# A change to a kernel

A Trainium2 kernel in raw Bass. Each change is traced through the code before it is run; then its result is given, and at the end why.

## The inputs

From the reference program:

~~~python
kernel_name = 'mk_decoder_postln_d1_seqx_r8_82f4a5'
~~~

The reference program's inputs, by name, type and shape:

~~~text
x: float32 [16, 64, 512]
ctx_4096: float32 [16, 64, 512]
pos_BxS2: int32 [16, 64]
mask_BxSxS2_ik0: int32 [16, 64, 64]
L0_attn_Wq: float32 [512, 512]
L0_attn_Wk: float32 [512, 128]
L0_attn_Wv: float32 [512, 128]
L0_attn_Wo: float32 [512, 512]
L0_xattn_Wq: float32 [512, 4096]
L0_xattn_Wk: float32 [512, 1024]
L0_xattn_Wv: float32 [512, 1024]
L0_xattn_Wo: float32 [4096, 512]
L0_ffn_weight: float32 [512, 512]
L0_ffn_bias: float32 [512]
L0_ffn_centroids: float32 [64, 512]
L0_ffn_assignments: int32 [512]
~~~

## The kernel

This version passes the check below. Parts that the changes do not touch are left out, as marked.

~~~python
from contextlib import ExitStack
import concourse.bass as bass
from concourse import mybir
F32 = mybir.dt.float32
F32R = mybir.dt.float32r
I32 = mybir.dt.int32
ALU = mybir.AluOpType
ACT = mybir.ActivationFunctionType
AX = mybir.AxisListType
P = 128
B, S, E = 16, 64, 512
T = B * S // P
EC = E // P
H1, G1, D1 = 32, 8, 16
KV1 = G1 * D1
SCALE1 = 1.0 / D1 ** 0.5
NEG1 = -1e38
H2, G2, D2 = 32, 8, 128
HG = H2 // G2
SCALE2 = 1.0 / D2 ** 0.5
NEG2 = -1e9 * D2 ** 0.5
UN = 4
U = G2 * UN
NC = 64
THRESHOLD, INV_TEMPERATURE = 0.01, 10.0
EPS = 1e-5
def bcast(ap, axis, n):
    v = ap.unsqueeze(axis)
    shape = list(v.shape)
    shape[axis] = n
    return v.broadcast_to(shape)
def decoder_layer(nc, x, ctx_in, pos, mask, w1q, w1k, w1v, w1o, w2q, w2k, w2v, w2o,
                  fw, fbias, fcent, fassign, c_ident, c_causal, c_rope1, c_rope2, out):
    stack = ExitStack()
    with stack:
        def sb(name, n, dt=F32, p=P):
            return stack.enter_context(nc.sbuf_tensor(name, [p, n], dt))
        def sem(name):
            return stack.enter_context(nc.semaphore(name))
# ... lines 40 to 47 left out
        class Carver:
            def __init__(self, arena, at):
                self.arena, self.at = arena, at
            def take(self, n):
                v = self.arena[:, self.at:self.at + n]
                self.at += n
                return v
        def parts(carver, n):
            return [carver.take(n), carver.take(n)]
        def cut(ap, **kw):
            names = list(kw)
            return ap.rearrange(f"p ({' '.join(names)}) -> p {' '.join(names)}", **kw)
        r = Carver(arena_r, 0)
        xT = [cut(v, c=EC, n=B * S) for v in parts(r, EC * B * S)]
        r1, r2, r3 = (Carver(arena_r, r.at) for _ in range(3))
        f = Carver(arena_f, 0)
        raw = f.take(5120)
        res = cut(f.take(T * E), t=T, n=E)
        cs = cut(f.take(T * P), t=T, n=P)
        f1, f2, f3 = (Carver(arena_f, f.at) for _ in range(3))
        w1 = [cut(v, c=EC, n=E + 2 * KV1) for v in parts(r1, EC * (E + 2 * KV1))]
        w1out = [cut(v, c=HG, n=E) for v in parts(r1, HG * E)]
        xt = [cut(v, c=EC, n=P) for v in parts(r1, EC * P)]
        stack_q = cut(r1.take(H1 * 64), h=H1, r=64)
        stack_k = cut(r1.take(G1 * 128), g=G1, r=128)
        qT1 = cut(r1.take(16 * P), b=2, j=16, q=S)
        kT1 = cut(r1.take(G1 * P), g=G1, n=P)
        vpad = [cut(v, b=2, n=640) for v in parts(r1, 2 * 640)]
        pT1 = [cut(v, b=2, j=4, a=2, n=P) for v in parts(r1, G1 * 2 * P)]
        at1 = [cut(v, a=4, b=2, q=S) for v in parts(r1, 4 * P)]
        x_st = f1.take(E)
        t1q, t2q = f1.take(E), f1.take(E)
        t1k, t2k = f1.take(KV1), f1.take(KV1)
        sc1 = [f1.take(512), f1.take(512)]
        p1 = [f1.take(512) for _ in range(4)]
        x1n = f1.take(E)
        v_raw, v_sw = f1.take(KV1), f1.take(KV1)
        w1_raw = cut(raw[:, 0:EC * (E + 2 * KV1)], c=EC, n=E + 2 * KV1)
        w1out_raw = cut(raw[:, EC * (E + 2 * KV1):5120], c=HG, n=E)
        cT = [cut(v, c=EC, n=B * S) for v in parts(r2, EC * B * S)]
        r3.at = r2.at
        w2q_s = [cut(v, c=EC, n=HG * D2) for v in parts(r2, EC * HG * D2)]
        w2kv_s = [cut(v, c=EC, n=2 * D2) for v in parts(r2, EC * 2 * D2)]
        w2o_s = [cut(v, h=HG, n=E) for v in parts(r2, HG * E)]
        qT2 = [cut(v, b=4, h=HG, q=S) for v in parts(r2, HG * 2 * P)]
        kT2 = parts(r2, 2 * P)
        v2 = [[cut(v, i=2, n=D2) for v in parts(r2, 2 * D2)] for _ in range(2)]
        pT2 = [cut(v, i=2, n=2 * P) for v in parts(r2, 4 * P)]
        at2 = [cut(v, h=HG, n=2 * P) for v in parts(r2, HG * 2 * P)]
        ctx_raw = cut(f2.take(T * E), t=T, n=E)
        sc2 = [f2.take(512) for _ in range(UN)]
        f2b = Carver(arena_f, f.at)
        u1q = [f2b.take(512), f2b.take(512)]
        u2q = [f2b.take(512), f2b.take(512)]
        u1k, u2k = f2b.take(256), f2b.take(256)
        p2 = f2b.take(512)
        w2q_raw = cut(raw[:, 0:2048], c=EC, n=512)
        w2kv_raw = cut(raw[:, 2048:3072], c=EC, n=256)
        w2o_raw = cut(raw[:, 3072:5120], h=HG, n=E)
        fwT = [cut(v, c=EC, n=E) for v in parts(r3, EC * E)]
        fcT = [cut(v, c=EC, n=NC) for v in parts(r3, EC * NC)]
        masked = [f3.take(E), f3.take(E)]
        y_out = [f3.take(E), f3.take(E)]
        fw_raw = cut(raw[:, 0:2048], c=EC, n=E)
        fc_raw = raw[0:NC, 2048:2560]
# ... lines 113 to 129 left out
        banks = [stack.enter_context(nc.psum_tensor(f"bank{i}", [P, 512], F32)) for i in range(8)]
# ... lines 131 to 133 left out
        d_pos, d_cs = sem("d_pos"), sem("d_cs")
        d_mask, d_ctx, d_v = sem("d_mask"), sem("d_ctx"), sem("d_v")
        d_w2q, d_w2kv, d_w2o = sem("d_w2q"), sem("d_w2kv"), sem("d_w2o")
        d_fw, d_fc, d_out = sem("d_fw"), sem("d_fc"), [sem("d_out0"), sem("d_out1")]
        s_w1h, s_w1l, s_init, s_dinit = sem("s_w1h"), sem("s_w1l"), sem("s_init"), sem("s_dinit")
        s_w1oh, s_w1ol = sem("s_w1oh"), sem("s_w1ol")
        s_gate = sem("s_gate")
# ... lines 141 to 143 left out
        s_qh, s_ql, s_kh, s_kl = sem("s_qh"), sem("s_ql"), sem("s_kh"), sem("s_kl")
        s_vr, s_vh, s_vl = sem("s_vr"), sem("s_vh"), sem("s_vl")
        s_qk, s_qke = sem("s_qk"), sem("s_qke")
        s_s, s_cp, s_mx, s_sub = sem("s_s"), sem("s_cp"), sem("s_mx"), sem("s_sub")
        s_ex, s_sum, s_rc, s_pn = sem("s_ex"), sem("s_sum"), sem("s_rc"), sem("s_pn")
        s_pt, s_ph, s_pl = sem("s_pt"), sem("s_ph"), sem("s_pl")
        s_pv, s_ah, s_al, s_wo = sem("s_pv"), sem("s_ah"), sem("s_al"), sem("s_wo")
        s_res, s_ln, s_lp, s_x1n = sem("s_res"), sem("s_ln"), sem("s_lp"), sem("s_x1n")
        s_x1c, s_x1T, s_x1h, s_x1l = sem("s_x1c"), sem("s_x1T"), sem("s_x1h"), sem("s_x1l")
# ... lines 153 to 159 left out
        c_pv, c_ah, c_al, c_wo, c_acc = (sem(n) for n in ("c_pv", "c_ah", "c_al", "c_wo", "c_acc"))
        f_wT, f_wh, f_wl, f_st, f_var, f_pow, f_xn, f_hit = (
            sem(n) for n in ("f_wT", "f_wh", "f_wl", "f_st", "f_var", "f_pow", "f_xn", "f_hit"))
        f_sel, f_m, f_r = sem("f_sel"), sem("f_m"), sem("f_r")
        f_xT, f_xh, f_xl, f_dots, f_dense, f_dn = (
            sem(n) for n in ("f_xT", "f_xh", "f_xl", "f_dots", "f_dense", "f_dn"))
        f_v, f_p, f_cnt, f_rs, f_ex, f_y, f_g = (sem(n) for n in ("f_v", "f_p", "f_cnt", "f_rs", "f_ex", "f_y", "f_g"))
        PASSES = ((0, 0), (0, 1), (1, 0))
        def stages(u):
            return (u >= 1, u >= 2) if isinstance(u, int) else (True, True)
        def tile_stages(i):
            return (i < T, i + 1 < T, i >= 1, i >= 2) if isinstance(i, int) else (True,) * 4
        def halves(part, b):
            for h in range(2):
                rows = slice(S * h, S * h + S)
                yield (part[rows, b].rearrange("p (j x) -> p j x", x=160)[:, :, D1 * h:D1 * h + D1],
                       (v_raw if b == h else v_sw)[rows].rearrange("p (j two d) -> p j two d", two=2, d=D1)[:, :, h, :])
        def f32(ap):
            return ap.bitcast(F32)
        block = stack.enter_context(nc.Block())
        @block.sync
        def _(sp):
            def load_x(t):
                sp.dma_start(x_st, x[bass.ds(t * P, P), :]).then_inc(d_x, 16)
            sp.dma_start(x_st, x[0:P, :]).then_inc(d_x, 16)
            sp.dma_start(ident[:], c_ident).then_inc(d_const, 16)
            sp.dma_start(causal[:], c_causal).then_inc(d_const, 16)
            sp.dma_start(rope1[:], c_rope1).then_inc(d_const, 16)
            for w, at, n in ((w1q, 0, E), (w1k, E, KV1), (w1v, E + KV1, KV1)):
                sp.dma_start(w1_raw[:, :, at:at + n], w.rearrange("(c p) n -> p c n", p=P)).then_inc(d_w1, 16)
            w1o_v = w1o.rearrange("(g h d) n -> g d h n", g=G1, h=HG)
            for g in range(G1):
                sp.dma_start(w1out_raw[D1 * g:D1 * g + D1, :, :], w1o_v[g]).then_inc(d_w1o, 16)
            sp.dma_start(res, x.rearrange("(t p) n -> p t n", p=P)).then_inc(d_res, 16)
            sp.dma_start(pos_i[:], pos).then_inc(d_pos, 16)
            for i in range(2):
                sp.dma_start(mask_i[S * i:S * i + S, :].rearrange("q (b k) -> q b k", b=B),
                             mask.rearrange("b q k -> q b k")).then_inc(d_mask, 16)
            def next_x(t):
                sp.wait_ge(s_xT, t)
                load_x(t)
            def swap_v(t, first):
                sp.wait_ge(s_vr, t + 1)
                if not first:
                    sp.wait_ge(s_vl, t)
                for i in range(2):
                    sp.dma_start(v_sw[S * i:S * i + S, :], v_raw[S - S * i:2 * S - S * i, :]).then_inc(d_v, 16)
            next_x(1)
            swap_v(0, True)
            next_x(2)
            with sp.Fori(1, T - 2) as t:
                swap_v(t, False)
                next_x(t + 2)
            swap_v(T - 2, False)
            swap_v(T - 1, False)
            sp.wait_ge(s_x1l, T)
            sp.wait_ge(s_x1c, T)
            sp.dma_start(ctx_raw, ctx_in.rearrange("(t p) n -> p t n", p=P)).then_inc(d_ctx, 16)
            wq_v = w2q.rearrange("(c p) n -> p c n", p=P)
            wk_v = w2k.rearrange("(c p) n -> p c n", p=P)
            wv_v = w2v.rearrange("(c p) n -> p c n", p=P)
            def load_q(g):
                sp.dma_start(w2q_raw, wq_v[:, :, bass.ds(g * HG * D2, HG * D2)]).then_inc(d_w2q, 16)
            def load_kv(g):
                sp.dma_start(w2kv_raw[:, :, 0:D2], wk_v[:, :, bass.ds(g * D2, D2)]).then_inc(d_w2kv, 16)
                sp.dma_start(w2kv_raw[:, :, D2:2 * D2], wv_v[:, :, bass.ds(g * D2, D2)]).then_inc(d_w2kv, 16)
            def load_o(g):
                sp.dma_start(w2o_raw, w2o[bass.ds(g * HG * D2, HG * D2), :].rearrange("(h p) n -> p h n", p=P)
                             ).then_inc(d_w2o, 16)
# ... lines 229 to 252 left out
        def _(pe):
            def product(bank, lhs, rhs, chunks, inc=None):
                for c in range(chunks):
                    for n, (a, b) in enumerate(PASSES):
                        mm = pe.matmul(bank, lhs(a, c), rhs(b, c), start=(c == 0 and n == 0),
                                       stop=(c == chunks - 1 and n == 2))
                return mm
            TX, BQ, BKV, TR, SB, BO = banks[0], banks[1], banks[2], banks[3:5], banks[5:7], banks[7]
            def a_stage(t):
                pe.wait_ge(d_x, 16 * (t + 1))
                for c in range(EC):
                    mm = pe.transpose(BQ[:, c * P:(c + 1) * P], x_st[:, c * P:(c + 1) * P], ident[:])
                mm.then_inc(s_xT, 1)
            def b_stage(t, first):
                pe.wait_ge(s_xl, t + 1)
                for c in range(EC):
                    if first:
                        pe.wait_ge(s_w1l, c + 1)
                    for n, (a, b) in enumerate(PASSES):
                        mm = pe.matmul(BQ[:], xt[a][:, c, :], w1[b][:, c, 0:E], start=(c == 0 and n == 0),
                                       stop=(c == EC - 1 and n == 2))
                mm.then_inc(s_q, 1)
            def kv_stage(t):
                product(BKV[:, 0:2 * KV1], lambda a, c: xt[a][:, c, :],
                        lambda b, c: w1[b][:, c, E:E + 2 * KV1], EC).then_inc(s_kv, 1)
            def pt_stage(v, u):
                if u < 2:
                    pe.wait_ge(s_qke, 6 * v + 5 + u)
                else:
                    pe.wait_ge(s_pl, 4 * v + u - 1)
                pe.wait_ge(s_pn, 4 * v + u + 1)
                for i in range(4):
                    mm = pe.transpose(TR[u % 2][:, i * P:(i + 1) * P], p1[u][:, i * P:(i + 1) * P], ident[:])
                mm.then_inc(s_pt, 1)
            def pv_stage(v, half_, first):
                if half_ == 0:
                    pe.wait_ge(s_vl, v + 1)
                    if not first:
                        pe.wait_ge(s_al, v)
                pe.wait_ge(s_pl, 4 * v + 2 * half_ + 2)
                for j in range(2 * half_, 2 * half_ + 2):
                    for n, (a, k) in enumerate(PASSES):
                        for b in range(2):
                            mm = pe.matmul(BO[:, 2 * P * b:2 * P * (b + 1)], vpad[a][:, b, j * P:(j + 1) * P],
                                           pT1[k][:, b, j, :, :].rearrange("p a n -> p (a n)"),
                                           start=(j == 0 and n == 0 and b == 0), stop=(j == 3 and n == 2),
                                           skip_group_check=True)
                if half_ == 1:
                    mm.then_inc(s_pv, 1)
            def qk_stage(t, first):
                pe.wait_ge(s_ql, t + 1)
# ... lines 304 to 316 left out
            def wo_stage(v, first):
                pe.wait_ge(s_al, v + 1)
                if not first:
                    pe.wait_ge(s_res, v)
                else:
                    pe.wait_ge(s_w1ol, 1)
                product(TX[:], lambda a, c: at1[a][:, c, :, :].rearrange("p b q -> p (b q)"),
                        lambda b, c: w1out[b][:, 2 * (c % 2) + c // 2, :], 4).then_inc(s_wo, 1)
            def s_stage(t, units, first):
                for u in units:
                    if u % 2 == 0:
                        pe.wait_ge(s_qke, 6 * t + 3 + 3 * (u // 2))
                    if u >= 2 or not first:
                        pe.wait_ge(s_cp, 4 * t + u - 1)
                    rows = slice(S * (u % 2), S * (u % 2) + S)
                    for i in range(4):
                        g = 4 * (u // 2) + i
                        for b in range(2):
                            mm = pe.matmul(SB[u % 2][:, (4 * b + i) * S:(4 * b + i + 1) * S],
                                           qT1[rows, b, 2 * g:2 * g + 2, :].rearrange("p j q -> p (j q)"),
                                           kT1[rows, g, b * S:(b + 1) * S], start=True, stop=True)
                    mm.then_inc(s_s, 1)
            def x1_stage(w, i):
                pe.wait_ge(s_x1n, w + 1)
                if i is not None:
                    pe.wait_ge(s_rk, i + 1)
                    pe.wait_ge(s_vr, i + 1)
                for c in range(EC):
                    mm = pe.transpose(BKV[:, c * P:(c + 1) * P], x1n[:, c * P:(c + 1) * P], ident[:])
                mm.then_inc(s_x1T, 1)
            def tile_steps(i):
                new, following, old, oldest = tile_stages(i)
                v, w = i - 1, i - 2
                start = not old
                if new:
                    b_stage(i, start)
                    if oldest:
                        pe.wait_ge(s_res, i - 1)
                    kv_stage(i)
                if old:
                    pt_stage(v, 0)
                    pt_stage(v, 1)
                    pv_stage(v, 0, not oldest)
                    pt_stage(v, 2)
                    pt_stage(v, 3)
                    pv_stage(v, 1, not oldest)
                if following:
                    pe.wait_ge(s_rq, i + 1)
                    a_stage(i + 1)
                if new:
                    qk_stage(i, start)
                    s_stage(i, (0, 1), start)
                if oldest:
                    x1_stage(w, i if new else None)
                if old:
                    wo_stage(v, not oldest)
                if new:
                    s_stage(i, (2, 3), start)
            pe.wait_ge(d_const, 48)
# ... lines 376 to 386 left out
            CT = banks[0:4]
# ... lines 388 to 395 left out
            def q_proj(u, c, i, first):
                if not first:
                    pe.wait_ge(c_rq, 2 * u + i - 1)
                tok = slice((2 * c + i) * P, (2 * c + i + 1) * P)
                product(BQ2[i][:], lambda a, e: xT[a][:, e, tok], lambda b, e: w2q_s[b][:, e, :], EC
                        ).then_inc(c_q, 1)
            def kv_proj(u, c, i, first):
                if i == 0 and not first:
                    pe.wait_ge(c_rk, u)
                    pe.wait_ge(c_vl, u)
                tok = slice((2 * c + i) * P, (2 * c + i + 1) * P)
                mm = product(BKV2[:, 256 * i:256 * i + 256], lambda a, e: cT[a][:, e, tok],
                             lambda b, e: w2kv_s[b][:, e, :], EC)
                if i == 1:
                    mm.then_inc(c_kv, 1)
            def p_turn(v):
                pe.wait_ge(c_trl, 3 * v + 2)
                pe.wait_ge(c_pn, v + 1)
                for i in range(2):
                    for h in range(2):
                        mm = pe.transpose(TR2[0][:, (2 * i + h) * P:(2 * i + h + 1) * P],
                                          p2[:, (2 * h + i) * P:(2 * h + i + 1) * P], ident[:])
                mm.then_inc(c_pt, 1)
# ... lines 419 to 440 left out
            def k_turn(u):
                pe.wait_ge(c_trl, 3 * u + 1)
                pe.wait_ge(c_ks, u + 1)
                for i in range(2):
                    mm = pe.transpose(TR2[1][:, i * P:(i + 1) * P], u1k[:, i * P:(i + 1) * P], ident[:])
                mm.then_inc(c_tr, 1)
            def out_proj(i, heads):
                for h in heads:
                    for n, (a, b) in enumerate(PASSES):
                        mm = pe.matmul(BO2[i][:], at2[a][:, h, i * P:(i + 1) * P], w2o_s[b][:, h, :],
                                       start=(h == 0 and n == 0), stop=(h == HG - 1 and n == 2))
                if heads[-1] == HG - 1:
                    mm.then_inc(c_wo, 1)
# ... lines 454 to 464 left out
            def slot(u, g, c):
# ... lines 466 to 481 left out
                if old:
                    pe.wait_ge(c_al, 2 * v + 2)
                    pe.wait_ge(c_wol, 4 * (g if c > 0 else g - 1) + 4)
                    out_proj(0, range(HG // 2))
                k_turn(u)
# ... lines 487 to 498 left out
            WT = (banks[0], banks[1], banks[2], banks[4])
# ... lines 500 to 514 left out
            def x3_turn(t):
                pe.wait_ge(f_xn, t + 1)
                if t < 2:
                    pe.wait_ge(f_wl, t + 2)
                else:
                    pe.wait_ge(f_xl, t - 1)
                for c in range(EC):
                    mm = pe.transpose(banks[1 + t % 2][:, c * P:(c + 1) * P], res[:, t, c * P:(c + 1) * P], ident[:])
                mm.then_inc(f_xT, 1)
            def cluster_dots(t):
                pe.wait_ge(f_xl, t + 1)
                product(banks[5][:, t * NC:(t + 1) * NC], lambda a, c: xT[a][:, c, t * P:(t + 1) * P],
                        lambda b, c: fcT[b][:, c, :], EC).then_inc(f_dots, 1)
            DB = (banks[3], banks[4], banks[6], banks[7], banks[1], banks[2])
            def dense(t):
                if t >= len(DB):
                    pe.wait_ge(f_dn, t - len(DB) + 1)
                product(DB[t % len(DB)][:], lambda a, c: xT[a][:, c, t * P:(t + 1) * P],
                        lambda b, c: fwT[b][:, c, :], EC).then_inc(f_dense, 1)
# ... lines 534 to 542 left out
            for t in range(2):
                cluster_dots(t)
            for t in range(2, 6):
                x3_turn(t + 2)
                cluster_dots(t)
            dense(0)
            cluster_dots(6)
            cluster_dots(7)
            dense(1)
            pe.wait_ge(c_acc, 2 * U)
            dense(2)
            pe.wait_ge(f_hit, 1)
            pe.wait_ge(s_dinit, 4)
            pe.matmul(banks[0][0:NC, 0:P], any_hit, ones[:], start=True, stop=True).then_inc(f_cnt, 1)
            dense(3)
            pe.wait_ge(f_rs, 1)
            pe.matmul(banks[0][:], cluster_hit[0:NC, :], onehot, start=True, stop=True).then_inc(f_cnt, 1)
            for t in range(4, T):
                dense(t)
        @block.scalar
        def _(act):
            def copy(dst, src, done):
                act.activation(dst, src, ACT.Copy).then_inc(done, 1)
            def x_high(t):
                act.wait_ge(s_xT, t + 1)
                copy(xt[0], banks[1][:].rearrange("p (c n) -> p c n", c=EC), s_xh)
            x_high(0)
            act.wait_ge(d_w1, 48)
            for c in range(EC):
                copy(w1[0][:, c, :], w1_raw[:, c, :], s_w1h)
            def p_high(v, u, first):
                act.wait_ge(s_pt, 4 * v + u + 1)
                if u == 0 and not first:
                    act.wait_ge(s_pv, v)
                copy(pT1[0][:, :, 2 * (u // 2):2 * (u // 2) + 2, u % 2, :],
                     banks[3 + u % 2][:].rearrange("p (b j n) -> p b j n", b=2, j=2), s_ph)
            def at_high(v, first):
                act.wait_ge(s_pv, v + 1)
                if not first:
                    act.wait_ge(s_wo, v)
                copy(at1[0], banks[7][:].rearrange("p (b a q) -> p a b q", b=2, a=4), s_ah)
            def expo(v, u):
                act.wait_ge(s_sub, 4 * v + u + 1)
                act.activation(p1[u], p1[u], ACT.Exp, scale=SCALE1).then_inc(s_ex, 1)
            def tile_steps(i):
                new, following, old, oldest = tile_stages(i)
                v, w = i - 1, i - 2
                if old:
                    expo(v, 2)
                    expo(v, 3)
                    p_high(v, 0, not oldest)
                    p_high(v, 1, not oldest)
                if new:
                    act.wait_ge(s_kv, i + 1)
                    if old:
                        act.wait_ge(s_vl, i)
                    copy(v_raw, banks[2][:, KV1:2 * KV1], s_vr)
                    act.wait_ge(s_qs, i + 1)
                    if old:
                        act.wait_ge(s_qk, 6 * i)
                    copy(stack_q.rearrange("p h (a b d) -> p h a b d", a=2, b=2)[:, :, 0],
                         bcast(t1q.rearrange("p (h d) -> p h d", h=H1), 2, 2), s_qh)
                    act.wait_ge(s_ks, i + 1)
                    copy(stack_k.rearrange("p g (a b d) -> p g a b d", a=4, b=2)[:, :, :, 0],
                         bcast(t1k.rearrange("p (g d) -> p g d", g=G1), 2, 4), s_kh)
                if old:
                    p_high(v, 2, not oldest)
                    p_high(v, 3, not oldest)
                if old:
                    at_high(v, not oldest)
                if new:
                    act.wait_ge(d_v, 32 * (i + 1))
                    for b in range(2):
                        for h, (dst, src) in enumerate(halves(vpad[0], b)):
                            ins = act.activation(dst, src, ACT.Copy)
                    ins.then_inc(s_vh, 1)
                if following:
                    x_high(i + 1)
                if new:
                    n_q = n_k = 0
                    if old:
                        act.wait_ge(s_s, 4 * i)
                    for j, kind in enumerate("qqkqqk"):
                        act.wait_ge(s_qk, 6 * i + j + 1)
                        src = banks[3 + j % 2][:].rearrange("p (g n) -> p g n", g=4)
                        if kind == "q":
                            copy(qT1[:, :, 4 * n_q:4 * n_q + 4, :].rearrange("p b j q -> p j b q"),
                                 src.rearrange("p g (b q) -> p g b q", b=2), s_qke)
                            n_q += 1
                        else:
                            copy(kT1[:, 4 * n_k:4 * n_k + 4, :], src, s_qke)
                            n_k += 1
                if oldest:
                    act.wait_ge(s_x1n, w + 1)
                    copy(res[:, bass.ds(w, 1), :].rearrange("p t n -> p (t n)"), x1n, s_x1c)
                    x1_high(w)
                if new:
                    expo(i, 0)
                    expo(i, 1)
            def x1_high(w):
                act.wait_ge(s_x1T, w + 1)
                copy(xT[0][:, :, bass.ds(w * P, P)], banks[2][:].rearrange("p (c n) -> p c n", c=EC), s_x1h)
            act.wait_ge(s_init, 3)
            act.wait_ge(d_res, 16)
            tile_steps(0)
            act.wait_ge(d_w1o, 16 * G1)
            copy(w1out[0], w1out_raw, s_w1oh)
            tile_steps(1)
            with act.Fori(2, T - 1) as t:
# ... lines 652 to 655 left out
            act.wait_ge(s_x1n, w + 1)
            copy(res[:, w, :], x1n, s_x1c)
            x1_high(w)
            act.wait_ge(s_x1l, T)
            for t in range(T):
                act.wait_ge(c_xT, t + 1)
                copy(cT[0][:, :, t * P:(t + 1) * P], banks[t % 4][:].rearrange("p (c n) -> p c n", c=EC), c_xh)
            def wq_high(g, c):
                act.wait_ge(d_w2q, 16 * (g + 1))
                copy(w2q_s[0][:, c, :], w2q_raw[:, c, :], c_wqh)
            def wkv_high(g, i):
                act.wait_ge(d_w2kv, 32 * (g + 1))
                copy(w2kv_s[0][:, 2 * i:2 * i + 2, :], w2kv_raw[:, 2 * i:2 * i + 2, :], c_wkh)
            def wo_high(g, h):
                act.wait_ge(d_w2o, 16 * (g + 1))
                copy(w2o_s[0][:, h, :], w2o_raw[:, h, :], c_woh)
            def turn_high(u, n):
                act.wait_ge(c_tr, 3 * u + n + 1)
                if n < 2:
                    copy(qT2[0][:, 2 * n:2 * n + 2].rearrange("p b h q -> p h b q"),
                         cut(banks[4 - n][:], h=HG, b=2, q=S), c_trh)
                else:
                    copy(kT2[0], banks[4][:, 0:2 * P], c_trh)
            def at2_high(v, s):
                act.wait_ge(c_pv, 2 * v + s + 1)
                copy(at2[0].rearrange("p h (i s q) -> p s i h q", i=2, s=2)[:, s],
                     banks[6 + s][:].rearrange("p (i h q) -> p i h q", i=2, h=HG), c_ah)
# ... lines 683 to 736 left out
            def fw_high(c):
                act.wait_ge(f_wT, c + 1)
                copy(fwT[0][:, c, :], banks[(0, 1, 2, 4)[c]][:], f_wh)
            def x3_high(t):
                act.wait_ge(f_xT, t + 1)
                copy(xT[0][:, :, t * P:(t + 1) * P], banks[1 + t % 2][:].rearrange("p (c n) -> p c n", c=EC), f_xh)
            fw_high(0)
            fw_high(1)
            act.wait_ge(c_pt, v + 1)
            act.wait_ge(c_pv, 2 * v)
            copy(pT2[0], banks[3][:].rearrange("p (i n) -> p i n", i=2), c_ph)
            fw_high(2)
            fw_high(3)
            act.wait_ge(f_wT, EC + 1)
            copy(fcT[0], banks[0][:, 0:EC * NC].rearrange("p (c n) -> p c n", c=EC), f_wh)
            act.wait_ge(c_wo, 2 * v)
            at2_high(v, 0)
            at2_high(v, 1)
            for t in range(T):
                x3_high(t)
            act.wait_ge(f_v, 5)
            act.activation(dots, dots, ACT.Exp, scale=INV_TEMPERATURE).then_inc(f_ex, 1)
        @block.gpsimd
        def _(pool):
            pool.memset(f32(vpad[0]), 0.0).then_inc(s_init, 1)
            pool.memset(f32(vpad[1]), 0.0).then_inc(s_init, 1)
            pool.memset(half[:], -0.5).then_inc(s_init, 1)
            pool.memset(half8, -0.5).then_inc(s_dinit, 1)
            pool.memset(ones[:], 1.0).then_inc(s_dinit, 1)
            for i in range(2):
                pool.memset(sc1[i], NEG1).then_inc(s_dinit, 1)
            pool.wait_ge(d_pos, 16)
            for t in range(T):
                pool.indirect_dma_start(cs[:, t, :], None, c_rope2,
                                        bass.IndirectOffsetOnAxis(ap=pos_i[:, t:t + 1], axis=0)).then_inc(d_cs, 16)
            def sub(v, u, first):
                pool.wait_ge(s_mx, 4 * v + u + 1)
                if not first:
                    pool.wait_ge(s_pt, 4 * v + u - 3)
                pool.tensor_tensor(cut(p1[u], b=8, k=S), cut(sc1[u % 2], b=8, k=S), bcast(mx1[u], 2, S),
                                   ALU.subtract).then_inc(s_sub, 1)
            def norm(v, u):
                pool.wait_ge(s_rc, 4 * v + u + 1)
                pool.tensor_tensor(cut(p1[u], b=8, k=S), cut(p1[u], b=8, k=S), bcast(sm1[u], 2, S),
                                   ALU.mult).then_inc(s_pn, 1)
            def root1(w):
                pool.wait_ge(s_ln, 3 * w + 3)
                pool.tensor_tensor(rstd, mv[:, 1:2], half, ALU.pow).then_inc(s_lp, 1)
            def tile_steps(i):
                new, following, old, oldest = tile_stages(i)
                v, w = i - 1, i - 2
                if old:
                    norm(v, 0)
                    sub(v, 2, not oldest)
                    norm(v, 1)
                    sub(v, 3, not oldest)
                if new:
                    pool.wait_ge(s_rq, i + 1)
                    pool.tensor_tensor(t1q, t1q, t2q, ALU.add).then_inc(s_qs, 1)
                if old:
                    norm(v, 2)
                    norm(v, 3)
                if new:
                    pool.wait_ge(s_rk, i + 1)
                    pool.tensor_tensor(t1k, t1k, t2k, ALU.add).then_inc(s_ks, 1)
                    pool.wait_ge(s_kh, i + 1)
                    sk = stack_k.rearrange("p g (a b d) -> p g a b d", a=4, b=2)
                    pool.tensor_tensor(sk[:, :, :, 1], bcast(t1k.rearrange("p (g d) -> p g d", g=G1), 2, 4),
                                       f32(sk[:, :, :, 0]), ALU.subtract).then_inc(s_kl, 1)
                if oldest:
                    root1(w)
                if new:
                    sub(i, 0, not old)
                    sub(i, 1, not old)
            pool.wait_ge(s_init, 3)
            tile_steps(0)
            tile_steps(1)
            with pool.Fori(2, T - 1) as t:
                tile_steps(t)
            tile_steps(T - 1)
            tile_steps(T)
            root1(T - 1)
            pool.wait_ge(s_x1l, T)
            for i in range(UN):
                pool.memset(sc2[i], NEG2).then_inc(c_init, 1)
            def sum_q(u, i):
                pool.wait_ge(c_rq, 2 * u + i + 1)
                pool.tensor_tensor(u1q[i], u1q[i], u2q[i], ALU.add).then_inc(c_qs, 1)
            def wq_low(g, c):
                pool.wait_ge(c_wqh, 4 * g + c + 1)
                pool.tensor_tensor(w2q_s[1][:, c, :], w2q_raw[:, c, :], f32(w2q_s[0][:, c, :]),
                                   ALU.subtract).then_inc(c_wql, 1)
            def wkv_low(g, i):
                cs_ = slice(2 * i, 2 * i + 2)
                pool.wait_ge(c_wkh, 2 * g + i + 1)
                pool.tensor_tensor(w2kv_s[1][:, cs_, :], w2kv_raw[:, cs_, :], f32(w2kv_s[0][:, cs_, :]),
                                   ALU.subtract).then_inc(c_wkl, 1)
            def wo_low(g, h):
                pool.wait_ge(c_woh, 4 * g + h + 1)
                pool.tensor_tensor(w2o_s[1][:, h, :], w2o_raw[:, h, :], f32(w2o_s[0][:, h, :]),
                                   ALU.subtract).then_inc(c_wol, 1)
            def softmax_steps(v, c, before):
                pool.wait_ge(c_mx, v + 1)
                if before:
                    pool.wait_ge(c_pt, v)
                pool.tensor_tensor(cut(p2, b=8, k=S), cut(sc2[c], b=8, k=S), bcast(mx2, 2, S),
                                   ALU.subtract).then_inc(c_sub, 1)
                pool.wait_ge(c_rc, v + 1)
                pool.tensor_tensor(cut(p2, b=8, k=S), cut(p2, b=8, k=S), bcast(sm2, 2, S),
                                   ALU.mult).then_inc(c_pn, 1)
# ... lines 847 to 878 left out
            def root(t, n):
                pool.wait_ge(f_var, n + 1)
                pool.tensor_tensor(rstd8[:, t:t + 1], var8[:, t:t + 1], half8[:, 0:1], ALU.pow).then_inc(f_pow, 1)
# ... lines 882 to 897 left out
        def _(dve):
            def low(dst, src, high, done):
                dve.tensor_tensor(dst, src, f32(high), ALU.subtract).then_inc(done, 1)
            def hold():
                dve.sem_inc(s_gate, 1)
            def x_low(t):
                dve.wait_ge(s_xh, t + 1)
                low(xt[1], banks[1][:].rearrange("p (c n) -> p c n", c=EC), xt[0], s_xl)
            def rope_q(t, first):
                q = banks[1][:].rearrange("p (h d) -> p h d", h=H1)
                t1, t2 = (v.rearrange("p (h d) -> p h d", h=H1) for v in (t1q, t2q))
                dve.wait_ge(s_q, t + 1)
                if not first:
                    dve.wait_ge(s_ql, t)
                dve.tensor_tensor(t1, q, bcast(rope1[:, 0:D1], 1, H1), ALU.mult)
                sin = bcast(rope1[:, D1:D1 + 8], 1, H1)
                dve.scalar_tensor_tensor(t2[:, :, 0:D1:2], q[:, :, 1:D1:2], -1.0, sin, ALU.mult, ALU.mult)
                dve.tensor_tensor(t2[:, :, 1:D1:2], q[:, :, 0:D1:2], sin, ALU.mult).then_inc(s_rq, 1)
            def rope_k(t, first):
                k = banks[2][:, 0:KV1].rearrange("p (h d) -> p h d", h=G1)
                t1, t2 = (v.rearrange("p (h d) -> p h d", h=G1) for v in (t1k, t2k))
                dve.wait_ge(s_kv, t + 1)
                dve.wait_ge(s_vr, t + 1)
                if not first:
                    dve.wait_ge(s_kl, t)
                dve.tensor_tensor(t1, k, bcast(rope1[:, 0:D1], 1, G1), ALU.mult)
                sin = bcast(rope1[:, D1:D1 + 8], 1, G1)
                dve.scalar_tensor_tensor(t2[:, :, 0:D1:2], k[:, :, 1:D1:2], -1.0, sin, ALU.mult, ALU.mult)
                dve.tensor_tensor(t2[:, :, 1:D1:2], k[:, :, 0:D1:2], sin, ALU.mult).then_inc(s_rk, 1)
            def p_low(v, u):
                dve.wait_ge(s_ph, 4 * v + u + 1)
                js = slice(2 * (u // 2), 2 * (u // 2) + 2)
                low(pT1[1][:, :, js, u % 2, :], banks[3 + u % 2][:].rearrange("p (b j n) -> p b j n", b=2, j=2),
                    pT1[0][:, :, js, u % 2, :], s_pl)
            def q_low(t):
                dve.wait_ge(s_qh, t + 1)
                sq = stack_q.rearrange("p h (a b d) -> p h a b d", a=2, b=2)
                low(sq[:, :, 1], bcast(t1q.rearrange("p (h d) -> p h d", h=H1), 2, 2), sq[:, :, 0], s_ql)
            def at_low(v):
                dve.wait_ge(s_ah, v + 1)
                low(at1[1], banks[7][:].rearrange("p (b a q) -> p a b q", b=2, a=4), at1[0], s_al)
            def v_low(t):
                dve.wait_ge(s_vh, t + 1)
                for b in range(2):
                    for (dst, src), (high, _) in zip(halves(vpad[1], b), halves(vpad[0], b)):
                        ins = dve.tensor_tensor(dst, src, f32(high), ALU.subtract)
                ins.then_inc(s_vl, 1)
            def residual(v):
                return res[:, bass.ds(v, 1), :].rearrange("p t n -> p (t n)")
            def add1(v):
                dve.wait_ge(s_wo, v + 1)
                dve.tensor_tensor(residual(v), banks[0][:], residual(v), ALU.add).then_inc(s_res, 1)
            def stats1(w):
                dve.wait_ge(s_res, w + 1)
                hold()
                dve.bn_stats(st6, residual(w)).then_inc(s_ln, 1)
            def moments1(w):
                dve.wait_ge(s_ln, 3 * w + 1)
                hold()
                dve.bn_aggr(mv, st6).then_inc(s_ln, 1)
                dve.wait_ge(s_ln, 3 * w + 2)
                dve.tensor_scalar(mv[:, 1:2], mv[:, 1:2], EPS, None, ALU.add).then_inc(s_ln, 1)
            def norm1(w):
                dve.wait_ge(s_lp, w + 1)
                dve.tensor_scalar(x1n, residual(w), mv[:, 0:1], rstd, ALU.subtract, ALU.mult).then_inc(s_x1n, 1)
            def x1_low(w):
                dve.wait_ge(s_x1h, w + 1)
                low(xT[1][:, :, bass.ds(w * P, P)], banks[2][:].rearrange("p (c n) -> p c n", c=EC),
                    xT[0][:, :, bass.ds(w * P, P)], s_x1l)
            def masked_max(v, u, first):
                dve.wait_ge(s_s, 4 * v + u + 1)
                if u >= 2 or not first:
                    dve.wait_ge(s_sub, 4 * v + u - 1)
                sc = cut(sc1[u % 2], b=8, k=S)
                hold()
                dve.copy_predicated(sc, bcast(causal[:], 1, 8), cut(banks[5 + u % 2][:], b=8, k=S)).then_inc(s_cp, 1)
                dve.wait_ge(s_cp, 4 * v + u + 1)
                dve.tensor_reduce(mx1[u], sc, AX.X, ALU.max).then_inc(s_mx, 1)
            def total(v, u):
                dve.wait_ge(s_ex, 4 * v + u + 1)
                dve.tensor_reduce(sm1[u], cut(p1[u], b=8, k=S), AX.X, ALU.add).then_inc(s_sum, 1)
                dve.wait_ge(s_sum, 4 * v + u + 1)
                dve.reciprocal(sm1[u], sm1[u]).then_inc(s_rc, 1)
            def tile_steps(i):
                new, following, old, oldest = tile_stages(i)
                v, w = i - 1, i - 2
                if old:
                    masked_max(v, 2, not oldest)
                    total(v, 1)
                    masked_max(v, 3, not oldest)
                if new:
                    rope_q(i, not old)
                    rope_k(i, not old)
                if old:
                    total(v, 2)
                    p_low(v, 0)
                    total(v, 3)
                    p_low(v, 1)
                if new:
                    q_low(i)
                if old:
                    p_low(v, 2)
                    p_low(v, 3)
                    at_low(v)
                if new:
                    v_low(i)
                if oldest:
                    stats1(w)
                if following:
                    x_low(i + 1)
                if oldest:
                    moments1(w)
                    norm1(w)
                if new:
                    masked_max(i, 0, not old)
                    masked_max(i, 1, not old)
                if oldest:
                    x1_low(w)
                if new:
                    total(i, 0)
                if old:
                    add1(v)
            x_low(0)
            for c in range(EC):
                dve.wait_ge(s_w1h, c + 1)
                low(w1[1][:, c, :], w1_raw[:, c, :], w1[0][:, c, :], s_w1l)
            dve.wait_ge(d_const, 48)
            dve.wait_ge(s_dinit, 4)
            dve.wait_ge(s_init, 3)
            dve.wait_ge(d_res, 16)
            tile_steps(0)
            dve.wait_ge(s_w1oh, 1)
            low(w1out[1], w1out_raw, w1out[0], s_w1ol)
            tile_steps(1)
            with dve.Fori(2, T - 1) as t:
                tile_steps(t)
            tile_steps(T - 1)
            tile_steps(T)
            stats1(T - 1)
            moments1(T - 1)
            norm1(T - 1)
            x1_low(T - 1)
            for t in range(T):
                dve.wait_ge(c_xh, t + 1)
                low(cT[1][:, :, t * P:(t + 1) * P], banks[t % 4][:].rearrange("p (c n) -> p c n", c=EC),
                    cT[0][:, :, t * P:(t + 1) * P], c_xl)
            def w_low(part, raw_, n, high_done, low_done):
                for c in range(n):
                    cs_ = slice(c * EC // n, (c + 1) * EC // n)
                    dve.wait_ge(high_done, c + 1)
                    low(part[1][:, cs_, :], raw_[:, cs_, :], part[0][:, cs_, :], low_done)
            def rope2_q(u, c, i, first):
                dve.wait_ge(c_q, 2 * u + i + 1)
# ... lines 1051 to 1070 left out
            def turn_low(u, n):
                dve.wait_ge(c_trh, 3 * u + n + 1)
                if n < 2:
                    high, lo_ = (w[:, 2 * n:2 * n + 2].rearrange("p b h q -> p h b q") for w in qT2)
                    low(lo_, cut(banks[4 - n][:], h=HG, b=2, q=S), high, c_trl)
                else:
                    low(kT2[1], banks[4][:, 0:2 * P], kT2[0], c_trl)
            def accumulate(v, c, i):
                dve.wait_ge(c_wo, 2 * v + i + 1)
                y = res[:, 2 * c + i, :]
                dve.tensor_tensor(y, banks[6 + i][:], y, ALU.add).then_inc(c_acc, 1)
                if isinstance(v, int) and v >= U - UN:
                    dve.wait_ge(c_acc, 2 * v + i + 1)
                    stats(2 * c + i, 2 * c + i)
            def stats(t, n):
                hold()
                dve.bn_stats(st6b, res[:, t, :]).then_inc(f_st, 1)
                dve.wait_ge(f_st, 2 * n + 1)
                hold()
                dve.bn_aggr(mv8[:, 2 * t:2 * t + 2], st6b).then_inc(f_st, 1)
                dve.wait_ge(f_st, 2 * n + 2)
                dve.tensor_scalar(var8[:, t:t + 1], mv8[:, 2 * t + 1:2 * t + 2], EPS, None, ALU.add).then_inc(f_var, 1)
            def masked_max2(v, c):
                sc = sc2[c].rearrange("p (h n) -> p h n", h=2)
                dve.wait_ge(c_s, v + 1)
                hold()
                dve.copy_predicated(sc, bcast(mask_i[:, c * 4 * S:(c + 1) * 4 * S], 1, 2),
                                    banks[5][:].rearrange("p (h n) -> p h n", h=2)).then_inc(c_cp, 1)
                dve.wait_ge(c_cp, v + 1)
                dve.tensor_reduce(mx2, cut(sc2[c], b=8, k=S), AX.X, ALU.max).then_inc(c_mx, 1)
            def total2(v):
                dve.wait_ge(c_ex, v + 1)
                dve.tensor_reduce(sm2, cut(p2, b=8, k=S), AX.X, ALU.add).then_inc(c_sum, 1)
                dve.wait_ge(c_sum, v + 1)
                dve.reciprocal(sm2, sm2).then_inc(c_rc, 1)
            def p2_low(v):
                dve.wait_ge(c_ph, v + 1)
                low(pT2[1], banks[3][:].rearrange("p (i n) -> p i n", i=2), pT2[0], c_pl)
            def at2_low(v):
                for s in range(2):
                    dve.wait_ge(c_ah, 2 * v + s + 1)
                    at = [w.rearrange("p h (i s q) -> p s i h q", i=2, s=2)[:, s] for w in at2]
                    low(at[1], banks[6 + s][:].rearrange("p (i h q) -> p i h q", i=2, h=HG), at[0], c_al)
# ... lines 1114 to 1151 left out
            def norm_tile(t):
                dve.wait_ge(f_pow, t + 1)
                dve.tensor_scalar(res[:, t, :], res[:, t, :], mv8[:, 2 * t:2 * t + 1], rstd8[:, t:t + 1],
                                  ALU.subtract, ALU.mult).then_inc(f_xn, 1)
            def fw_low(c):
                dve.wait_ge(f_wh, c + 1)
                low(fwT[1][:, c, :], banks[(0, 1, 2, 4)[c]][:], fwT[0][:, c, :], f_wl)
            def x3_low(t):
                dve.wait_ge(f_xh, t + 1)
                at = slice(t * P, (t + 1) * P)
                low(xT[1][:, :, at], banks[1 + t % 2][:].rearrange("p (c n) -> p c n", c=EC), xT[0][:, :, at], f_xl)
# ... lines 1163 to 1187 left out
            n = 0
            def step(ins):
                nonlocal n
                n += 1
                ins.then_inc(f_v, 1)
                dve.wait_ge(f_v, n)
            dve.wait_ge(f_g, 1)
# ... lines 1195 to 1219 left out
            DB = (banks[3], banks[4], banks[6], banks[7], banks[1], banks[2])
            for t in range(T + 2):
# ... lines 1222 to 1232 left out
                if t >= 2:
# ... lines 1234 to 1237 left out
                    dve.tensor_scalar(y_out[w % 2], res[:, w, :], mv8[:, 2 * w:2 * w + 1], rstd8[:, w:w + 1],
                                      ALU.subtract, ALU.mult).then_inc(f_y, 1)
_INS = ["x", "ctx_4096", "pos_BxS2", "mask_BxSxS2_ik0", "L0_attn_Wq", "L0_attn_Wk", "L0_attn_Wv", "L0_attn_Wo",
        "L0_xattn_Wq", "L0_xattn_Wk", "L0_xattn_Wv", "L0_xattn_Wo",
# ... lines 1242 to 1255 left out
def kernel(**inputs):
# ... lines 1257 to 1272 left out
    for name, a in arrays.items():
        args.append(nc.dram_tensor(name, a.shape, _mybir.dt.from_np(a.dtype), kind="ExternalInput").ap())
    out = nc.dram_tensor("out_0", (B * S, E), F32, kind="ExternalOutput").ap()
# ... lines 1276 to 1279 left out
~~~

## The check

Each version is built for the chip and then run in the instruction-level simulator with its race detector on. The run must end, and the outputs must be finite and agree with the reference within bounds. A version can fail by a data race, a semaphore race, a deadlock, NaN or inf, wrong values, a read of memory that it has not written, or a refusal by the build. The simulator fills memory that was never written with NaN and refuses most reads of bytes that still belong to an earlier tile.

## Change 1, to the kernel above

~~~diff
--- before.py
+++ after.py
@@ -81,7 +81,8 @@
         sc1 = [f1.take(512), f1.take(512)]
         p1 = [f1.take(512) for _ in range(4)]
         x1n = f1.take(E)
-        v_raw, v_sw = f1.take(KV1), f1.take(KV1)
+        v_raw = f1.take(KV1)
+        v_st = cut(f1.take(2 * G1 * D1), b=2, j=4, x=2 * D1)
         w1_raw = cut(raw[:, 0:EC * (E + 2 * KV1)], c=EC, n=E + 2 * KV1)
         w1out_raw = cut(raw[:, EC * (E + 2 * KV1):5120], c=HG, n=E)
         cT = [cut(v, c=EC, n=B * S) for v in parts(r2, EC * B * S)]
@@ -169,11 +170,8 @@
             return (u >= 1, u >= 2) if isinstance(u, int) else (True, True)
         def tile_stages(i):
             return (i < T, i + 1 < T, i >= 1, i >= 2) if isinstance(i, int) else (True,) * 4
-        def halves(part, b):
-            for h in range(2):
-                rows = slice(S * h, S * h + S)
-                yield (part[rows, b].rearrange("p (j x) -> p j x", x=160)[:, :, D1 * h:D1 * h + D1],
-                       (v_raw if b == h else v_sw)[rows].rearrange("p (j two d) -> p j two d", two=2, d=D1)[:, :, h, :])
+        def v_blocks(part):
+            return part.rearrange("p b (j x) -> p b j x", x=P + 2 * D1)[:, :, :, 0:2 * D1]
         def f32(ap):
             return ap.bitcast(F32)
         block = stack.enter_context(nc.Block())
@@ -198,20 +196,24 @@
             def next_x(t):
                 sp.wait_ge(s_xT, t)
                 load_x(t)
-            def swap_v(t, first):
+            def stage_v(t, first):
                 sp.wait_ge(s_vr, t + 1)
                 if not first:
                     sp.wait_ge(s_vl, t)
-                for i in range(2):
-                    sp.dma_start(v_sw[S * i:S * i + S, :], v_raw[S - S * i:2 * S - S * i, :]).then_inc(d_v, 16)
+                for b in range(2):
+                    for h in range(2):
+                        sp.dma_start(v_st[S * h:S * h + S, b, :, D1 * h:D1 * h + D1],
+                                     v_raw[S * b:S * b + S].rearrange("p (j x) -> p j x", x=2 * D1)
+                                     [:, :, D1 * h:D1 * h + D1]).then_inc(d_v, 16)
             next_x(1)
-            swap_v(0, True)
+            sp.wait_ge(s_dinit, 5)
+            stage_v(0, True)
             next_x(2)
             with sp.Fori(1, T - 2) as t:
-                swap_v(t, False)
+                stage_v(t, False)
                 next_x(t + 2)
-            swap_v(T - 2, False)
-            swap_v(T - 1, False)
+            stage_v(T - 2, False)
+            stage_v(T - 1, False)
             sp.wait_ge(s_x1l, T)
             sp.wait_ge(s_x1c, T)
             sp.dma_start(ctx_raw, ctx_in.rearrange("(t p) n -> p t n", p=P)).then_inc(d_ctx, 16)
@@ -356,8 +358,8 @@
                 if old:
                     pt_stage(v, 0)
                     pt_stage(v, 1)
+                    pt_stage(v, 2)
                     pv_stage(v, 0, not oldest)
-                    pt_stage(v, 2)
                     pt_stage(v, 3)
                     pv_stage(v, 1, not oldest)
                 if following:
@@ -552,7 +554,7 @@
             pe.wait_ge(c_acc, 2 * U)
             dense(2)
             pe.wait_ge(f_hit, 1)
-            pe.wait_ge(s_dinit, 4)
+            pe.wait_ge(s_dinit, 5)
             pe.matmul(banks[0][0:NC, 0:P], any_hit, ones[:], start=True, stop=True).then_inc(f_cnt, 1)
             dense(3)
             pe.wait_ge(f_rs, 1)
@@ -589,33 +591,30 @@
                 v, w = i - 1, i - 2
                 if old:
                     expo(v, 2)
-                    expo(v, 3)
-                    p_high(v, 0, not oldest)
-                    p_high(v, 1, not oldest)
                 if new:
                     act.wait_ge(s_kv, i + 1)
                     if old:
                         act.wait_ge(s_vl, i)
                     copy(v_raw, banks[2][:, KV1:2 * KV1], s_vr)
+                if old:
+                    expo(v, 3)
+                    p_high(v, 0, not oldest)
+                    p_high(v, 1, not oldest)
+                    p_high(v, 2, not oldest)
+                if new:
                     act.wait_ge(s_qs, i + 1)
                     if old:
                         act.wait_ge(s_qk, 6 * i)
                     copy(stack_q.rearrange("p h (a b d) -> p h a b d", a=2, b=2)[:, :, 0],
                          bcast(t1q.rearrange("p (h d) -> p h d", h=H1), 2, 2), s_qh)
+                if old:
+                    p_high(v, 3, not oldest)
+                if new:
                     act.wait_ge(s_ks, i + 1)
                     copy(stack_k.rearrange("p g (a b d) -> p g a b d", a=4, b=2)[:, :, :, 0],
                          bcast(t1k.rearrange("p (g d) -> p g d", g=G1), 2, 4), s_kh)
                 if old:
-                    p_high(v, 2, not oldest)
-                    p_high(v, 3, not oldest)
-                if old:
                     at_high(v, not oldest)
-                if new:
-                    act.wait_ge(d_v, 32 * (i + 1))
-                    for b in range(2):
-                        for h, (dst, src) in enumerate(halves(vpad[0], b)):
-                            ins = act.activation(dst, src, ACT.Copy)
-                    ins.then_inc(s_vh, 1)
                 if following:
                     x_high(i + 1)
                 if new:
@@ -632,6 +631,9 @@
                         else:
                             copy(kT1[:, 4 * n_k:4 * n_k + 4, :], src, s_qke)
                             n_k += 1
+                if new:
+                    act.wait_ge(d_v, 64 * (i + 1))
+                    copy(v_blocks(vpad[0]), v_st, s_vh)
                 if oldest:
                     act.wait_ge(s_x1n, w + 1)
                     copy(res[:, bass.ds(w, 1), :].rearrange("p t n -> p (t n)"), x1n, s_x1c)
@@ -763,6 +765,7 @@
             pool.memset(half[:], -0.5).then_inc(s_init, 1)
             pool.memset(half8, -0.5).then_inc(s_dinit, 1)
             pool.memset(ones[:], 1.0).then_inc(s_dinit, 1)
+            pool.memset(v_st, 0.0).then_inc(s_dinit, 1)
             for i in range(2):
                 pool.memset(sc1[i], NEG1).then_inc(s_dinit, 1)
             pool.wait_ge(d_pos, 16)
@@ -790,11 +793,11 @@
                     sub(v, 2, not oldest)
                     norm(v, 1)
                     sub(v, 3, not oldest)
+                    norm(v, 2)
                 if new:
                     pool.wait_ge(s_rq, i + 1)
                     pool.tensor_tensor(t1q, t1q, t2q, ALU.add).then_inc(s_qs, 1)
                 if old:
-                    norm(v, 2)
                     norm(v, 3)
                 if new:
                     pool.wait_ge(s_rk, i + 1)
@@ -808,6 +811,9 @@
                 if new:
                     sub(i, 0, not old)
                     sub(i, 1, not old)
+                    pool.wait_ge(s_vh, i + 1)
+                    pool.tensor_tensor(v_blocks(vpad[1]), v_st, f32(v_blocks(vpad[0])),
+                                       ALU.subtract).then_inc(s_vl, 1)
             pool.wait_ge(s_init, 3)
             tile_steps(0)
             tile_steps(1)
@@ -936,12 +942,6 @@
             def at_low(v):
                 dve.wait_ge(s_ah, v + 1)
                 low(at1[1], banks[7][:].rearrange("p (b a q) -> p a b q", b=2, a=4), at1[0], s_al)
-            def v_low(t):
-                dve.wait_ge(s_vh, t + 1)
-                for b in range(2):
-                    for (dst, src), (high, _) in zip(halves(vpad[1], b), halves(vpad[0], b)):
-                        ins = dve.tensor_tensor(dst, src, f32(high), ALU.subtract)
-                ins.then_inc(s_vl, 1)
             def residual(v):
                 return res[:, bass.ds(v, 1), :].rearrange("p t n -> p (t n)")
             def add1(v):
@@ -985,22 +985,20 @@
                     masked_max(v, 2, not oldest)
                     total(v, 1)
                     masked_max(v, 3, not oldest)
+                    total(v, 2)
                 if new:
                     rope_q(i, not old)
-                    rope_k(i, not old)
-                if old:
-                    total(v, 2)
+                if old:
                     p_low(v, 0)
                     total(v, 3)
                     p_low(v, 1)
                 if new:
+                    rope_k(i, not old)
                     q_low(i)
                 if old:
                     p_low(v, 2)
                     p_low(v, 3)
                     at_low(v)
-                if new:
-                    v_low(i)
                 if oldest:
                     stats1(w)
                 if following:
@@ -1022,7 +1020,7 @@
                 dve.wait_ge(s_w1h, c + 1)
                 low(w1[1][:, c, :], w1_raw[:, c, :], w1[0][:, c, :], s_w1l)
             dve.wait_ge(d_const, 48)
-            dve.wait_ge(s_dinit, 4)
+            dve.wait_ge(s_dinit, 5)
             dve.wait_ge(s_init, 3)
             dve.wait_ge(d_res, 16)
             tile_steps(0)
~~~

### Trace

1. Hunks in order:
   - `v_sw` goes; `v_st` (2·4·32 = 256 floats) is carved after `v_raw`.
   - `halves` gives way to `v_blocks`, a `[128, 2, 4, 32]` view of `vpad` with block pitch 160.
   - SP: `swap_v` becomes `stage_v`, four DMAs per tile on `d_v`, with a new `s_dinit` 5 wait.
   - PE: `pt_stage(v, 2)` moves before `pv_stage(v, 0)`; the ones matmul now waits for `s_dinit` 5.
   - ACT: the `v_raw` copy moves between `expo(v, 2)` and `expo(v, 3)`, `p_high` calls are interleaved, and one `vpad[0]` copy follows the `s_qke` loop, waiting for `d_v` 64(i+1).
   - Pool: adds a `v_st` memset, moves `norm(v, 2)` up, and ends the tile with the `vpad[1]` subtract that increments `s_vl`.
   - DVE: `v_low` is removed, `total(v, 2)` moves before `rope_q`, `rope_k` after `p_low(v, 1)`, and the `s_dinit` wait is 5.

2. Space and aliases. Offsets in f1: x_st 0, t1q/t2q 512, t1k/t2k 1536, sc1 1792, p1 2816, x1n 4864, v_raw 5376, v_st 5504 to 5760. The f2 carver already reaches 4096 + 2048 = 6144, so the visible f1 extent stays below it. `v_st` overlaps `sc2[2]` (5120 to 5632) and `sc2[3]`. Could Pool's NEG2 memset hit live `v_st`? It follows `pool.wait_ge(s_x1l, T)`. That count descends from PE's `pv_stage(T-1)`, which waited for `s_vl` T, the last read of `v_st`. The last `v_raw` DMAs precede `s_vh` T. `ctx_raw` ends at 4096.

3. Data placement. The old code wrote, in rows half h and column b, `v_raw` if b == h and otherwise the swapped half, so the source rows were always half b, head 2j+h. The new DMA writes `v_st[S*h..., b, :, D1*h...]` from `v_raw[S*b...]`, columns 16h to 16h+16 of each 32. Example h=1, b=0: rows 64-127 receive rows 0-63, odd heads, columns 16-31. Same mapping. The other 16 columns stay at the memset 0.0, and the wider `vpad` write puts 0 where 0 already stood. The low part there is 0 − 0 = 0. `P + 2*D1` is 160, and 4·160 = 640. The product is unchanged.

4. First writes. Is `v_st` written before it is read? `pool.memset(v_st, 0.0)` is the third of five `s_dinit` increments. `sp.wait_ge(s_dinit, 5)` precedes `stage_v(0, True)`, so the memset cannot overwrite DMA data. ACT reads after `d_v`, Pool after `s_vh`, and both inherit that order. Pool needs only its own position columns (`d_pos`) after its memsets, so no cycle starts there. The printed PE and DVE waits were both raised to 5.

5. `d_v` counts. Tile 0 gives 4·16 = 64 and ACT waits for 64; tile 3 waits for 256; tile 7 waits for 512. Can tile t+1 DMAs fill tile t's count? `stage_v(t+1)` waits for `s_vl` t+1, and that increment follows `s_vh` t+1, which follows the full 64(t+1). The counts never mix, which matches the Trainium skill's statement in "DMA: Bandwidth & Descriptors" that only the full increment means all data landed. The four destinations are disjoint in rows or in bytes.

6. Reuse of buffers. `v_raw` at tile i is rewritten after `s_vl` i, hence after the DMAs of tile i−1. `v_st` is rewritten after `s_vl` t, hence after both ACT and Pool read it. `vpad[0]` at tile i is written after `at_high(v)` waited for `s_pv` i, so PE has finished `pv_stage(i-1)`. `vpad[1]` is written after `s_vh` i+1 and inherits the same fact. At tile 0 ACT waited for `s_init` 3, and so did Pool. PE reads both parts under `s_vl` v+1.

7. Operand rules. The Pool subtract has all operands in SBUF, starts on partition 0 and has three free dims; nothing is in PSUM. Pool already writes float32r lows for `stack_k`. ACT's copy has the same rank. A DMA moves float32 to float32 with 16-element runs and no cast. All are legal forms.

8. Middle tile, i=3, v=2. ACT: `expo(2,2)` needs `s_sub` 11. Pool supplies it after `norm(2,0)` (`s_rc` 9, DVE tile 2) and `s_mx` 11. The `v_raw` copy needs `s_kv` 4 and `s_vl` 3. Is `s_kv` 4 behind `expo(2,3)`? PE issues `b_stage(3)` and `kv_stage(3)` before any `pt_stage`; they need `s_xl` 4 and `s_res` 2, both from DVE tile 2. `s_vl` 3 is the end of Pool tile 2 and needs `s_vh` 3 from ACT tile 2. Neither depends on ACT tile 3.

9. Continue with softmax. DVE runs max 2, `total(2,1)`, max 3, `total(2,2)` (`s_ex` 11, available), and `rope_q`. Pool runs norm 0 (fed by DVE tile 2), then sub 2, norm 1, sub 3, norm 2, these four fed by those. ACT then does `expo(2,3)` and `p_high` 0 and 1. `p_high(2,2)` needs `s_pt` 11: PE needs `s_pl` 9 (DVE `p_low(2,0)`, fed by `p_high(2,0)`) and `s_pn` 11, given before Pool waits for `s_rq`. `total(2,3)` needs `s_ex` 12, issued by ACT before the `p_high` calls. `p_low(2,1)` gives `s_pl` 10, releasing `pv_stage(2,0)` and `pt_stage(2,3)`. Pool gives `s_pn` 12 after the q add.

10. Then `rope_k` has `s_kv` 4 and `s_vr` 4. ACT's `stack_q` copy has `s_qs` 4 and releases `q_low`. `p_high(2,3)` has `s_pt` 12. Pool's k add has `s_rk` 4, and ACT's `stack_k` copy follows. `p_low` 2 and 3 give `s_pl` 12, `pv_stage(2,1)` gives `s_pv` 3, and `at_high` and `at_low` follow. No edge points back.

11. Tile end. Pool stops at `s_vh` 4 after `sub(3,1)`. Does ACT need Pool before its v copy? It needs `s_qs`, `s_ks` and, through PE, `s_kl`, all earlier on Pool. SP's `stage_v(3)` sits after `next_x(4)`, which waits for `s_xT` 4 from PE tile 2. `expo(3,0)` needs `s_sub`, already issued. `total(3,0)` then completes.

12. Edges. Tile 0: `stage_v(0)` needs only `s_vr` 1 and `s_dinit`; `next_x(2)` needs `s_xT` 2, from PE tile 0 after `rope_q`. Tile 8 has no new part: ACT runs `expo` 2, 3 and `p_high` 0 to 3, and PE runs pt 0, 1, 2, pv 0, pt 3, pv 1. `p_high(7,3)` needs only `s_pl` 30. The SP loop 1 to 5 loads x up to tile 7, then stages 6 and 7.

13. PSUM. Bank 3 is rewritten by pt 2 after `s_pl` 4v+1, past both the ACT and DVE reads; bank 4 after 4v+2. Bank 2: ACT's read precedes DVE's by `s_vr`; `x1_stage` waits for `s_rk` and `s_vr`. `kv_stage(1)` has no direct wait, but `b_stage(1)` needs `s_xl` 2, and DVE issues `x_low(1)` after the moved `rope_k(0)`. Bank 7's `s_al` wait stays in `pv_stage`.

14. Waits lost with `v_low`. DVE lost `s_vh`. Does something lean on it? `x_low` has `s_xh`, `norm1` follows `x1_low` of the previous tile with `s_x1h`, and `at_low` has `s_ah`. `sm1[2]` rewritten by the earlier `total(v,2)` follows `s_ex`, from `sub(v,2)`, after Pool's `norm(v-1,2)`. Part of `qk_stage` is left out, but its place after pv 1 did not move.

15. Forecast: the riskiest access is the widened write of `vpad` while PE may read it; `act.wait_ge(s_pv, v + 1)` in `at_high` closes it. The reordered queues show no cycle. Residual risk lies in the unprinted arena size and `qk_stage`. A pass is expected.

Verdict before the run: it passes the check (chance of passing: 87 in 100).

### Result

The version passed the check.

## Why change 1 passed

A near version failed with a data race:

~~~text
RaceCondition: Serialization hazard (Pool instruction with Q7 core 4 reading SBUF partitions 64-79 then Pool instruction with Q7 core 0 reading SBUF partitions 64-79): the earlier instruction completes at semaphore $106 >= 128 and engine Pool has only waited for $106 >= 0 when the current instruction issues; two Q7 cores both reading, or both writing, the same 16 SBUF partitions at the same time can corrupt data and hang the Pool engine (seen on trn2 hardware). Make the Pool engine wait for the earlier instruction's completion before it issues the current one.
Earlier instruction:
[cut]
~~~

From that version to this one (the hunks that bear on the fault; 3 others are left out):

~~~diff
--- before.py
+++ after.py
@@ -82,5 +82,6 @@
         p1 = [f1.take(512) for _ in range(4)]
         x1n = f1.take(E)
-        v_raw, v_sw = f1.take(KV1), f1.take(KV1)
+        v_raw = f1.take(KV1)
+        v_st = cut(f1.take(2 * G1 * D1), b=2, j=4, x=2 * D1)
         w1_raw = cut(raw[:, 0:EC * (E + 2 * KV1)], c=EC, n=E + 2 * KV1)
         w1out_raw = cut(raw[:, EC * (E + 2 * KV1):5120], c=HG, n=E)
@@ -170,9 +171,6 @@
         def tile_stages(i):
             return (i < T, i + 1 < T, i >= 1, i >= 2) if isinstance(i, int) else (True,) * 4
-        def halves(part, b):
-            for h in range(2):
-                rows = slice(S * h, S * h + S)
-                yield (part[rows, b].rearrange("p (j x) -> p j x", x=160)[:, :, D1 * h:D1 * h + D1],
-                       (v_raw if b == h else v_sw)[rows].rearrange("p (j two d) -> p j two d", two=2, d=D1)[:, :, h, :])
+        def v_blocks(part):
+            return part.rearrange("p b (j x) -> p b j x", x=P + 2 * D1)[:, :, :, 0:2 * D1]
         def f32(ap):
             return ap.bitcast(F32)
@@ -199,18 +197,22 @@
                 sp.wait_ge(s_xT, t)
                 load_x(t)
-            def swap_v(t, first):
+            def stage_v(t, first):
                 sp.wait_ge(s_vr, t + 1)
                 if not first:
                     sp.wait_ge(s_vl, t)
-                for i in range(2):
-                    sp.dma_start(v_sw[S * i:S * i + S, :], v_raw[S - S * i:2 * S - S * i, :]).then_inc(d_v, 16)
+                for b in range(2):
+                    for h in range(2):
+                        sp.dma_start(v_st[S * h:S * h + S, b, :, D1 * h:D1 * h + D1],
+                                     v_raw[S * b:S * b + S].rearrange("p (j x) -> p j x", x=2 * D1)
+                                     [:, :, D1 * h:D1 * h + D1]).then_inc(d_v, 16)
             next_x(1)
-            swap_v(0, True)
+            sp.wait_ge(s_dinit, 5)
+            stage_v(0, True)
             next_x(2)
             with sp.Fori(1, T - 2) as t:
-                swap_v(t, False)
+                stage_v(t, False)
                 next_x(t + 2)
-            swap_v(T - 2, False)
-            swap_v(T - 1, False)
+            stage_v(T - 2, False)
+            stage_v(T - 1, False)
             sp.wait_ge(s_x1l, T)
             sp.wait_ge(s_x1c, T)
@@ -630,4 +632,7 @@
                             copy(kT1[:, 4 * n_k:4 * n_k + 4, :], src, s_qke)
                             n_k += 1
+                if new:
+                    act.wait_ge(d_v, 64 * (i + 1))
+                    copy(v_blocks(vpad[0]), v_st, s_vh)
                 if oldest:
                     act.wait_ge(s_x1n, w + 1)
@@ -801,16 +807,4 @@
                     pool.tensor_tensor(sk[:, :, :, 1], bcast(t1k.rearrange("p (g d) -> p g d", g=G1), 2, 4),
                                        f32(sk[:, :, :, 0]), ALU.subtract).then_inc(s_kl, 1)
-                    pool.wait_ge(d_v, 32 * (i + 1))
-                    if old:
-                        pool.wait_ge(s_pv, i)
-                    for b in range(2):
-                        for dst, src in halves(vpad[0], b):
-                            ins = pool.tensor_copy(dst, src)
-                    ins.then_inc(s_vh, 1)
-                    pool.wait_ge(s_vh, i + 1)
-                    for b in range(2):
-                        for (dst, src), (high, _) in zip(halves(vpad[1], b), halves(vpad[0], b)):
-                            ins = pool.tensor_tensor(dst, src, f32(high), ALU.subtract)
-                    ins.then_inc(s_vl, 1)
                 if oldest:
                     root1(w)
@@ -818,4 +812,7 @@
                     sub(i, 0, not old)
                     sub(i, 1, not old)
+                    pool.wait_ge(s_vh, i + 1)
+                    pool.tensor_tensor(v_blocks(vpad[1]), v_st, f32(v_blocks(vpad[0])),
+                                       ALU.subtract).then_inc(s_vl, 1)
             pool.wait_ge(s_init, 3)
             tile_steps(0)
~~~

The place where it could most easily have broken is the V split moved onto Pool. `pool.tensor_tensor(v_blocks(vpad[1]), v_st, f32(v_blocks(vpad[0])), ALU.subtract)` spans all 128 partitions from partition 0, so each Q7 core keeps the 16 partitions it has in the other printed Pool compute instructions. `stage_v` makes this possible: its DMAs do the half-height placement, and ACT writes `vpad[0]`.

The near version ran `pool.tensor_copy(dst, src)` and the subtract through `halves`, whose `rows = slice(S * h, S * h + S)` starts at 64 for h=1. Cores are counted from the operand's start, so core 0 then takes partitions 64-79. The message names core 4 on those partitions earlier, completing at `$106 >= 128`. That likely is the last `indirect_dma_start`, which reads `pos_i[:, t:t + 1]`: eight increments of 16 on `d_cs` make 128, and no printed Pool line waits for `d_cs`. The later one is likely the first h=1 copy.

The deciding rule, two Q7 cores reading the same 16 partitions without a completion wait, comes from the message. In the original kernel, ACT and DVE ran the `halves` work, so these cores were not involved. The chip was not run.

The trace in hindsight. Step 7's "starts on partition 0" is the deciding fact, used only as an operand rule; core overlap was never asked about, and step 15 ranked the `vpad` write as riskiest. Step 12 is false: "`p_high(7,3)` needs only `s_pl` 30". It waits for `s_pt` 32, and `pt_stage(7, 3)` waits for `s_pn` 32 as well as `s_pl` 30; `norm(7, 3)` supplies it, so the order still holds. The other counts recompute, among them `d_v` 64, 256, 512 and `v_st` ending at 5760. Steps 14 and 15 touched the left-out part of `qk_stage` and the arena size; the pass settles both doubts for the check.

To carry over. When work moves onto Pool, check the start partition of every operand against earlier Pool instructions, indirect DMAs included: a start at 64 gives partitions 64-79 to core 0 instead of core 4, and where another core read them in an earlier instruction and core 0 now reads them too (or both write them), it needs a wait for the earlier completion or an explicit drain.
